# A change to a kernel

A Trainium2 kernel in Tile. Each change is traced through the code before it is run; then its result is given, and at the end why.

## The inputs

From the reference program:

~~~python
kernel_name = 'mk_xattn_ffn_d1_seqx_r4_3297f5'
~~~

The reference program's inputs, by name, type and shape:

~~~text
x: float32 [32, 256, 256]
ctx_1024: float32 [32, 77, 256]
L0_xattn_Wq: float32 [256, 256]
L0_xattn_bq: float32 [256]
L0_xattn_Wk: float32 [256, 256]
L0_xattn_bk: float32 [256]
L0_xattn_Wv: float32 [256, 256]
L0_xattn_bv: float32 [256]
L0_xattn_Wo: float32 [256, 256]
L0_xattn_bo: float32 [256]
L0_ffn_w1_w: float32 [1024, 256]
L0_ffn_w1_s: float32 [1024]
L0_ffn_w2_w: float32 [1024, 256]
L0_ffn_w2_s: float32 [1024]
L0_ffn_h1_w: float32 [1024, 1024]
L0_ffn_h1_s: float32 [1024]
L0_ffn_h2_w: float32 [1024, 1024]
L0_ffn_h2_s: float32 [1024]
L0_ffn_w3_w: float32 [256, 1024]
L0_ffn_w3_s: float32 [256]
~~~

## The kernel

This version passes the check below.

~~~python
import numpy as np
from contextlib import ExitStack
import concourse.bass as bass
import concourse.tile as tile
from concourse import mybir
from concourse.masks import make_identity
from concourse._compat import with_exitstack
F32 = mybir.dt.float32
F32R = mybir.dt.float32r
AF = mybir.ActivationFunctionType
ALU = mybir.AluOpType
AX = mybir.AxisListType
PSUM = bass.MemoryType.PSUM
DRAM = bass.MemoryType.DRAM
B, T, D, NKEY, H, HD, DH = 32, 256, 256, 77, 8, 32, 1024
P = 128
KT = B * NKEY
GB = 4
NG = GB * NKEY
HK = H * NKEY
HG = HK // 2
NC = 5
EPS = 1e-5
SCALE = 1.0 / float(np.sqrt(HD))
S1, S2, SH1, SH2, BQ, BK, BV = 0, 8, 16, 24, 32, 34, 36
PAIRS = [(0, 0), (1, 0), (2, 0), (2, 1), (3, 1), (4, 1)]
def value_pieces():
    out = []
    for h in range(H):
        at, end = h * NKEY, (h + 1) * NKEY
        while at < end:
            c = at // P
            n = min(end, (c + 1) * P) - at
            out.append((PAIRS.index((c, h // 4)), at - c * P, n, h, at - h * NKEY))
            at += n
    return out
def f32(ap):
    return ap.bitcast(F32)
@with_exitstack
def xattn_ffn(ctx: ExitStack, tc: tile.TileContext, x, yT, wqT, wkT, wvT, woT,
              w1T, w2T, h1T, h2T, w3T, vecs, rows, mask, out):
    nc = tc.nc
    const = ctx.enter_context(tc.tile_pool(name="const", bufs=1))
    dram = ctx.enter_context(tc.tile_pool(name="dram", bufs=1, space=DRAM))
    psf = ctx.enter_context(tc.tile_pool(name="psf", bufs=4, space=PSUM))
    psa = ctx.enter_context(tc.tile_pool(name="psa", bufs=2, space=PSUM))
    psb = ctx.enter_context(tc.tile_pool(name="psb", bufs=1, space=PSUM))
    ident = const.tile([P, P], F32, name="ident")
    make_identity(nc, ident)
    vec = const.tile([P, 38], F32, name="vec")
    nc.sync.dma_start(vec, vecs)
    row = const.tile([P, 2, D], F32, name="row")
    nc.sync.dma_start(row, rows.rearrange("p (a d) -> p a d", a=2))
    msk = const.tile([P, NKEY], F32, name="msk")
    nc.sync.dma_start(msk, mask)
    nhalf = const.tile([P, 2], F32, name="nhalf")
    nc.gpsimd.memset(nhalf, -0.5)
    kd = dram.tile([P, 4, KT], F32, name="kd")
    vd = dram.tile([NKEY, B, 2, D], F32, name="vd")
    def split_weight(pool, stage, src, name):
        st = stage.tile([P, 2, D], F32, name=f"st_{name}", tag="stw")
        nc.sync.dma_start(st, src.rearrange("(k p) n -> p k n", p=P))
        w = pool.tile([P, 2, 2, D], F32R, name=name)
        nc.scalar.copy(w[:, 0], st)
        nc.vector.tensor_sub(w[:, 1], st, f32(w[:, 0]))
        return w
    with tc.tile_pool(name="kvw", bufs=1) as kvw, tc.tile_pool(name="kv", bufs=2) as kv, tc.tile_pool(name="wst", bufs=2) as wst:
        wq = split_weight(const, wst, wqT, "wq")
        wo = split_weight(const, wst, woT, "wo")
        wk = split_weight(kvw, wst, wkT, "wk")
        wv = split_weight(kvw, wst, wvT, "wv")
        for q in range(B // GB):
            y = kv.tile([P, 2, NG], F32, tag="y", name=f"y{q}")
            nc.sync.dma_start(y, yT[:, q * NG:(q + 1) * NG].rearrange("(k p) n -> p k n", p=P))
            yr = kv.tile([P, 2, 2, NG], F32R, tag="yr", name=f"yr{q}")
            nc.scalar.copy(yr[:, 0], y)
            nc.vector.tensor_sub(yr[:, 1], y, f32(yr[:, 0]))
            kr = kv.tile([P, 2, 2, NG], F32R, tag="kr", name=f"kr{q}")
            for g in range(2):
                pk = psa.tile([P, 512], F32, tag="a", name=f"pk{q}_{g}")
                n = 0
                for k in range(2):
                    for (a, b) in ((0, 0), (0, 1), (1, 0)):
                        nc.tensor.matmul(pk[:, :NG], lhsT=wk[:, a, k, g * P:(g + 1) * P], rhs=yr[:, b, k],
                                         start=n == 0, stop=n == 5)
                        n += 1
                bk = vec[:, BK + g:BK + g + 1]
                nc.scalar.activation(kr[:, g, 0], pk[:, :NG], AF.Identity, bias=bk)
                nc.vector.scalar_tensor_tensor(kr[:, g, 1], pk[:, :NG], bk, f32(kr[:, g, 0]), ALU.add, ALU.subtract)
            nc.sync.dma_start(kd[:, :, q * NG:(q + 1) * NG], f32(kr.rearrange("p g s n -> p (g s) n")))
            vr = kv.tile([NKEY, GB, 2, D], F32R, tag="vr", name=f"vr{q}")
            for i in range(GB):
                pv = psf.tile([P, 512], F32, tag="f", name=f"pv{q}_{i}")
                n = 0
                for k in range(2):
                    for (a, b) in ((0, 0), (0, 1), (1, 0)):
                        nc.tensor.matmul(pv[:NKEY, :D], lhsT=yr[:, a, k, i * NKEY:(i + 1) * NKEY], rhs=wv[:, b, k],
                                         start=n == 0, stop=n == 5)
                        n += 1
                nc.scalar.copy(vr[:, i, 0], pv[:NKEY, :D])
                nc.vector.tensor_sub(vr[:, i, 1], pv[:NKEY, :D], f32(vr[:, i, 0]))
            nc.sync.dma_start(vd[:, q * GB:(q + 1) * GB], f32(vr))
    wf = {}
    for name, src, kk, n in (("w1", w1T, 2, DH), ("w2", w2T, 2, DH), ("h1", h1T, 8, DH), ("h2", h2T, 8, DH), ("w3", w3T, 8, D)):
        w = const.tile([P, kk, n], F32R, name=name)
        step = max(1, 1024 // n)
        for k in range(0, kk, step):
            nc.gpsimd.dma_start(w[:, k:k + step], src[k * P:(k + step) * P].rearrange("(k p) n -> p k n", p=P))
        wf[name] = w
    NB = 1
    kbs = [const.tile([P, 2, 2, 4, NKEY], F32R, name=f"kb{i}") for i in range(NB)]
    vbs = [const.tile([P, 6, 2, P], F32R, name=f"vb{i}") for i in range(NB)]
    pbs = [const.tile([P, NC * P], F32, name=f"pb{i}") for i in range(2)]
    for t in kbs + vbs:
        nc.gpsimd.memset(f32(t), 0.0)
    for t in pbs:
        nc.gpsimd.memset(t[:, HK:], 0.0)
    w1p = ctx.enter_context(tc.tile_pool(name="work1", bufs=1))
    w2p = ctx.enter_context(tc.tile_pool(name="work2", bufs=2))
    w3p = ctx.enter_context(tc.tile_pool(name="work3", bufs=3))
    def load(b):
        kb, vb = kbs[b % NB], vbs[b % NB]
        xt = w2p.tile([P, 2, D], F32, tag="x", name=f"x{b}")
        nc.sync.dma_start(xt, x[b * T:(b + 1) * T].rearrange("(t p) d -> p t d", p=P))
        for j in range(4):
            r = slice(j * HD, (j + 1) * HD)
            nc.sync.dma_start(f32(kb[r, :, :, j].rearrange("p g s n -> p (g s) n")), kd[r, :, b * NKEY:(b + 1) * NKEY])
        for (p, r0, n, h, k0) in value_pieces():
            nc.sync.dma_start(f32(vb[r0:r0 + n, p, :, (h % 4) * HD:(h % 4 + 1) * HD]), vd[k0:k0 + n, b, :, h * HD:(h + 1) * HD])
        return xt, kb, vb
    def layernorm_T(src, b, what):
        st = w2p.tile([P, 2, 6], F32, tag="st", name=f"st{what}{b}")
        mv = w2p.tile([P, 2, 2], F32, tag="mv", name=f"mv{what}{b}")
        for t in range(2):
            nc.vector.bn_stats(st[:, t], src[:, t])
        for t in range(2):
            nc.vector.bn_aggr(mv[:, t], st[:, t])
        ve = w2p.tile([P, 2], F32, tag="ve", name=f"ve{what}{b}")
        nc.vector.tensor_scalar_add(ve, mv[:, :, 1], EPS)
        rs = w2p.tile([P, 2], F32, tag="rs", name=f"rs{what}{b}")
        nc.gpsimd.tensor_tensor(rs, ve, nhalf, ALU.pow)
        xn = w1p.tile([P, 2, D], F32, tag="xn", name=f"xn{what}{b}")
        for t in range(2):
            nc.vector.tensor_scalar(xn[:, t], src[:, t], mv[:, t, 0:1], rs[:, t:t + 1], ALU.subtract, ALU.mult)
        yield
        ps = psa.tile([P, 2, T], F32, tag="a", name=f"pt{what}{b}")
        for k in range(2):
            for t in range(2):
                nc.tensor.transpose(ps[:, k, t * P:(t + 1) * P], xn[:, t, k * P:(k + 1) * P], ident)
        xr = w1p.tile([P, 2, 2, T], F32R, tag=f"xr{what}", name=f"xr{what}{b}")
        nc.scalar.copy(xr[:, 0], ps)
        nc.vector.tensor_sub(xr[:, 1], ps, f32(xr[:, 0]))
        yield
        return xr
    def attention(b, loaded, res):
        xt, kb, vb = loaded
        xr = yield from layernorm_T(xt, b, "a")
        nc.gpsimd.tensor_tensor(xt, xt, row[:, 0:1].to_broadcast([P, 2, D]), ALU.add)
        pq = psa.tile([P, 2, T], F32, tag="a", name=f"pq{b}")
        for g in range(2):
            n = 0
            for k in range(2):
                for (a, c) in ((0, 0), (0, 1), (1, 0)):
                    nc.tensor.matmul(pq[:, g], lhsT=wq[:, a, k, g * P:(g + 1) * P], rhs=xr[:, c, k], start=n == 0, stop=n == 5)
                    n += 1
        qr = w1p.tile([P, 2, 2, T], F32R, tag="qr", name=f"qr{b}")
        for g in range(2):
            bq = vec[:, BQ + g:BQ + g + 1]
            nc.scalar.activation(qr[:, 0, g], pq[:, g], AF.Identity, bias=bq)
            nc.vector.scalar_tensor_tensor(qr[:, 1, g], pq[:, g], bq, f32(qr[:, 0, g]), ALU.add, ALU.subtract)
        yield
        pr = w1p.tile([P, 2, NC, T], F32R, tag="pr", name=f"pr{b}")
        for t in range(2):
            tt = slice(t * P, (t + 1) * P)
            pl = psb.tile([P, 2, 512], F32, tag="b", name=f"pl{b}_{t}")
            for g in range(2):
                for n, (a, c) in enumerate(((0, 0), (0, 1), (1, 0))):
                    nc.tensor.matmul(pl[:, g, :HG], lhsT=qr[:, a, g, tt], rhs=kb[:, g, c].rearrange("p h n -> p (h n)"),
                                     start=n == 0, stop=n == 2)
            lv = pl[:, :, :HG].rearrange("p g (h n) -> p g h n", n=NKEY)
            s = w2p.tile([P, H, NKEY], F32, tag="s", name=f"s{b}_{t}")
            sv = s.rearrange("p (g h) n -> p g h n", g=2)
            mx = w2p.tile([P, H], F32, tag="mx", name=f"mx{b}_{t}")
            src = lv
            if t == 0:
                for g in range(2):
                    nc.vector.tensor_add(sv[:, g], lv[:, g], msk.unsqueeze(1).to_broadcast([P, 4, NKEY]))
                src = sv
            nc.vector.tensor_reduce(mx.rearrange("p (g h) -> p g h", g=2), src, AX.X, ALU.max)
            for g in range(2):
                nc.vector.tensor_sub(sv[:, g], src[:, g], mx[:, g * 4:(g + 1) * 4].unsqueeze(2).to_broadcast([P, 4, NKEY]))
            nc.scalar.activation(s, s, AF.Exp, scale=SCALE)
            sm = w2p.tile([P, H], F32, tag="sm", name=f"sm{b}_{t}")
            nc.vector.tensor_reduce(sm, s, AX.X, ALU.add)
            nc.vector.reciprocal(sm, sm)
            pb = pbs[t]
            nc.vector.tensor_mul(pb[:, :HK].rearrange("p (h n) -> p h n", n=NKEY), s, sm.unsqueeze(2).to_broadcast([P, H, NKEY]))
            yield
            pp = psb.tile([P, 8, P], F32, tag="b", name=f"pp{b}_{t}")
            for c in range(NC):
                nc.tensor.transpose(pp[:, c], pb[:, c * P:(c + 1) * P], ident)
            nc.scalar.copy(pr[:, 0, :, tt], pp[:, :NC])
            nc.vector.tensor_sub(pr[:, 1, :, tt], pp[:, :NC], f32(pr[:, 0, :, tt]))
            yield
        pc = psa.tile([P, 2, T], F32, tag="a", name=f"pc{b}")
        for g in range(2):
            n = 0
            for p, (c, gg) in enumerate(PAIRS):
                if gg != g:
                    continue
                for (a, e) in ((0, 0), (0, 1), (1, 0)):
                    nc.tensor.matmul(pc[:, g], lhsT=vb[:, p, a], rhs=pr[:, e, c], start=n == 0, stop=n == 8)
                    n += 1
        cr = w1p.tile([P, 2, 2, T], F32R, tag="cr", name=f"cr{b}")
        for g in range(2):
            bv = vec[:, BV + g:BV + g + 1]
            nc.scalar.activation(cr[:, 0, g], pc[:, g], AF.Identity, bias=bv)
            nc.vector.scalar_tensor_tensor(cr[:, 1, g], pc[:, g], bv, f32(cr[:, 0, g]), ALU.add, ALU.subtract)
        yield
        po = psa.tile([P, 2, D], F32, tag="a", name=f"po{b}")
        for t in range(2):
            n = 0
            for g in range(2):
                for (a, c) in ((0, 0), (0, 1), (1, 0)):
                    nc.tensor.matmul(po[:, t], lhsT=cr[:, a, g, t * P:(t + 1) * P], rhs=wo[:, c, g], start=n == 0, stop=n == 5)
                    n += 1
        x1 = w2p.tile([P, 2, D], F32, tag="x1", name=f"x1_{b}")
        nc.vector.tensor_add(x1, po, xt)
        x2r = yield from layernorm_T(x1, b, "f")
        res[b] = (x1, x2r)
    def split(h, tag, b, m):
        r = w1p.tile([P, 2, 2, T], F32R, tag=tag, name=f"{tag}_{b}", bufs=1)
        nc.scalar.copy(r[:, 0], h)
        nc.vector.tensor_sub(r[:, 1], h, f32(r[:, 0]))
        return r
    def group(ps, w, m, acts, nk, at=(0, None)):
        for k in range(nk):
            if not (at[0] <= k < (nk if at[1] is None else at[1])):
                continue
            for e in range(2):
                nc.tensor.matmul(ps, lhsT=w[:, k, m * P:(m + 1) * P], rhs=acts(e, k), start=k == 0 and e == 0, stop=k == nk - 1 and e == 1)
    def hidden(b, name, w, sv, acts):
        outs = []
        prev = None
        for mm in range(4):
            ps = psf.tile([P, 2, T], F32, tag="f", name=f"p{name}{b}_{mm}")
            for i in range(2):
                group(ps[:, i], w, 2 * mm + i, acts, 8)
            h = w3p.tile([P, 2, T], F32, tag="h", name=f"h{name}{b}_{mm}")
            for i in range(2):
                m = 2 * mm + i
                nc.scalar.activation(h[:, i], ps[:, i], AF.Gelu, scale=vec[:, sv + m:sv + m + 1])
            outs.append(split(h, f"r{name}{mm}", b, mm))
            yield
        return outs
    def ffn(b, res):
        x1, x2r = res.pop(b)
        a1 = []
        for mm in range(4):
            pg = psf.tile([P, 2, T], F32, tag="f", name=f"pg{b}_{mm}")
            pu = psf.tile([P, 2, T], F32, tag="f", name=f"pu{b}_{mm}")
            for i in range(2):
                group(pg[:, i], wf["w1"], 2 * mm + i, lambda e, k: x2r[:, e, k], 2)
            for i in range(2):
                group(pu[:, i], wf["w2"], 2 * mm + i, lambda e, k: x2r[:, e, k], 2)
            sg = w2p.tile([P, 2, T], F32, tag="sg", name=f"sg{b}_{mm}")
            h = w3p.tile([P, 2, T], F32, tag="h", name=f"h0{b}_{mm}")
            for i in range(2):
                m = 2 * mm + i
                nc.scalar.activation(sg[:, i], pg[:, i], AF.Silu, scale=vec[:, S1 + m:S1 + m + 1])
                nc.vector.scalar_tensor_tensor(h[:, i], pu[:, i], vec[:, S2 + m:S2 + m + 1], sg[:, i], ALU.mult, ALU.mult)
            a1.append(split(h, f"rA{mm}", b, mm))
            yield
        a2 = yield from hidden(b, "B", wf["h1"], SH1, lambda e, k: a1[k // 2][:, e, k % 2])
        a3 = yield from hidden(b, "A", wf["h2"], SH2, lambda e, k: a2[k // 2][:, e, k % 2])
        ps = psf.tile([P, 2, D], F32, tag="f", name=f"po3{b}")
        for t in range(2):
            for k in range(8):
                for e in range(2):
                    nc.tensor.matmul(ps[:, t], lhsT=a3[k // 2][:, e, k % 2, t * P:(t + 1) * P], rhs=wf["w3"][:, k],
                                     start=k == 0 and e == 0, stop=k == 7 and e == 1)
        o = w1p.tile([P, 2, D], F32, tag="o", name=f"o{b}")
        nc.vector.tensor_mul(o, ps, row[:, 1:2].to_broadcast([P, 2, D]))
        nc.gpsimd.tensor_tensor(o, o, x1, ALU.add)
        nc.sync.dma_start(out[b * T:(b + 1) * T].rearrange("(t p) d -> p t d", p=P), o)
        yield
    res = {}
    loaded = {0: load(0)}
    for _ in attention(0, loaded.pop(0), res):
        pass
    for b in range(B):
        att = None
        if b + 1 < B:
            loaded[b + 1] = load(b + 1)
            att = attention(b + 1, loaded.pop(b + 1), res)
        for _ in ffn(b, res):
            if att is not None:
                next(att, None)
        if att is not None:
            for _ in att:
                pass
_INS = ["x", "yT", "wqT", "wkT", "wvT", "woT", "w1T", "w2T", "h1T", "h2T", "w3T", "vecs", "rows", "mask"]
def kernel(x, ctx_1024, L0_xattn_Wq, L0_xattn_bq, L0_xattn_Wk, L0_xattn_bk, L0_xattn_Wv, L0_xattn_bv,
           L0_xattn_Wo, L0_xattn_bo, L0_ffn_w1_w, L0_ffn_w1_s, L0_ffn_w2_w, L0_ffn_w2_s, L0_ffn_h1_w,
           L0_ffn_h1_s, L0_ffn_h2_w, L0_ffn_h2_s, L0_ffn_w3_w, L0_ffn_w3_s):
    import concourse.bacc as bacc
    from concourse.bass_utils import run_bass_kernel_spmd
    c = np.ascontiguousarray
    tr = lambda w: c(np.asarray(w).T)
    col = lambda v: np.asarray(v).reshape(-1, P).T
    q, j = np.arange(P)[:, None], np.arange(NKEY)[None, :]
    arrays = {
        "x": c(np.asarray(x).reshape(B * T, D)),
        "yT": tr(np.asarray(ctx_1024).reshape(KT, D)),
        "wqT": tr(L0_xattn_Wq), "wkT": tr(L0_xattn_Wk), "wvT": tr(L0_xattn_Wv), "woT": tr(L0_xattn_Wo),
        "w1T": tr(L0_ffn_w1_w), "w2T": tr(L0_ffn_w2_w), "h1T": tr(L0_ffn_h1_w), "h2T": tr(L0_ffn_h2_w), "w3T": tr(L0_ffn_w3_w),
        "vecs": c(np.concatenate([col(v) for v in (L0_ffn_w1_s, L0_ffn_w2_s, L0_ffn_h1_s, L0_ffn_h2_s,
                                                   L0_xattn_bq, L0_xattn_bk, L0_xattn_bv)], axis=1)),
        "rows": c(np.broadcast_to(np.concatenate([np.asarray(L0_xattn_bo), np.asarray(L0_ffn_w3_s)])[None], (P, 2 * D))),
        "mask": np.where(j <= q, 0.0, -1e38).astype(np.float32),
    }
    nc = bacc.Bacc("TRN2", target_bir_lowering=False, num_devices=1)
    args = [nc.dram_tensor(f"in_{n}", arrays[n].shape, mybir.dt.from_np(arrays[n].dtype), kind="ExternalInput").ap() for n in _INS]
    args.append(nc.dram_tensor("out_0", (B * T, D), F32, kind="ExternalOutput").ap())
    with tile.TileContext(nc) as tc:
        xattn_ffn(tc, *args)
    r = run_bass_kernel_spmd(nc, [{f"in_{n}": arrays[n] for n in _INS}], core_ids=[0])
    return r.results[0]["out_0"].reshape(B, T, D)
~~~

## The check

Each version is built for the chip and then run in the instruction-level simulator with its race detector on. The run must end, and the outputs must be finite and agree with the reference within bounds. A version can fail by a data race, a semaphore race, a deadlock, NaN or inf, wrong values, a read of memory that it has not written, or a refusal by the build. The simulator fills memory that was never written with NaN and refuses most reads of bytes that still belong to an earlier tile. Tile gives a tile its slot at its first write; tiles of one tag take their slots in the order in which the code first writes them, while other ready work may be reordered; a deadlock over slots is found when the kernel is built. The race detector takes semaphore waits and drains, with what follows from them, as order. Queue order serves between TensorE's matmuls and transposes, except in the row-tile case below; on another engine it does not order a compute instruction's write after an earlier compute instruction's read, whatever the distance. It also counts as data races, when nothing orders them, two engines on one PSUM bank and 32-partition quadrant, reads included; two matmuls from different row tiles of one tiling mode into one bank and quadrant; and two Pool instructions in which different Q7 cores both read or both write the same 16 partitions, the cores being counted from each operand's start partition. A wait on an engine's compute instruction covers its earlier compute instructions. Most reads of SBUF or PSUM bytes last written under another tensor's name are refused, padding included.

## Change 1, to the kernel above

~~~diff
--- before.py
+++ after.py
@@ -4,7 +4,6 @@
 import concourse.tile as tile
 from concourse import mybir
 from concourse.masks import make_identity
-from concourse._compat import with_exitstack
 F32 = mybir.dt.float32
 F32R = mybir.dt.float32r
 AF = mybir.ActivationFunctionType
@@ -20,6 +19,7 @@
 HK = H * NKEY
 HG = HK // 2
 NC = 5
+NCHECK = 22
 EPS = 1e-5
 SCALE = 1.0 / float(np.sqrt(HD))
 S1, S2, SH1, SH2, BQ, BK, BV = 0, 8, 16, 24, 32, 34, 36
@@ -36,141 +36,119 @@
     return out
 def f32(ap):
     return ap.bitcast(F32)
-@with_exitstack
-def xattn_ffn(ctx: ExitStack, tc: tile.TileContext, x, yT, wqT, wkT, wvT, woT,
-              w1T, w2T, h1T, h2T, w3T, vecs, rows, mask, out):
+def xattn_ffn(tc: tile.TileContext, x, yT, wqT, wkT, wvT, woT, w1T, w2T, h1T, h2T, w3T, vecs, rows, mask, out):
     nc = tc.nc
-    const = ctx.enter_context(tc.tile_pool(name="const", bufs=1))
-    dram = ctx.enter_context(tc.tile_pool(name="dram", bufs=1, space=DRAM))
-    psf = ctx.enter_context(tc.tile_pool(name="psf", bufs=4, space=PSUM))
-    psa = ctx.enter_context(tc.tile_pool(name="psa", bufs=2, space=PSUM))
-    psb = ctx.enter_context(tc.tile_pool(name="psb", bufs=1, space=PSUM))
+    whole = ExitStack()
+    const = whole.enter_context(tc.tile_pool(name="const", bufs=1))
+    dram = whole.enter_context(tc.tile_pool(name="dram", bufs=1, space=DRAM))
     ident = const.tile([P, P], F32, name="ident")
     make_identity(nc, ident)
     vec = const.tile([P, 38], F32, name="vec")
     nc.sync.dma_start(vec, vecs)
     row = const.tile([P, 2, D], F32, name="row")
-    nc.sync.dma_start(row, rows.rearrange("p (a d) -> p a d", a=2))
-    msk = const.tile([P, NKEY], F32, name="msk")
-    nc.sync.dma_start(msk, mask)
     nhalf = const.tile([P, 2], F32, name="nhalf")
     nc.gpsimd.memset(nhalf, -0.5)
+    ones = const.tile([P, P], F32, name="ones")
+    nc.gpsimd.memset(ones, 1.0)
+    inexact = const.tile([P, NCHECK], F32, name="inexact")
+    nc.gpsimd.memset(inexact, 0.0)
     kd = dram.tile([P, 4, KT], F32, name="kd")
     vd = dram.tile([NKEY, B, 2, D], F32, name="vd")
-    def split_weight(pool, stage, src, name):
-        st = stage.tile([P, 2, D], F32, name=f"st_{name}", tag="stw")
-        nc.sync.dma_start(st, src.rearrange("(k p) n -> p k n", p=P))
-        w = pool.tile([P, 2, 2, D], F32R, name=name)
-        nc.scalar.copy(w[:, 0], st)
-        nc.vector.tensor_sub(w[:, 1], st, f32(w[:, 0]))
-        return w
-    with tc.tile_pool(name="kvw", bufs=1) as kvw, tc.tile_pool(name="kv", bufs=2) as kv, tc.tile_pool(name="wst", bufs=2) as wst:
-        wq = split_weight(const, wst, wqT, "wq")
-        wo = split_weight(const, wst, woT, "wo")
-        wk = split_weight(kvw, wst, wkT, "wk")
-        wv = split_weight(kvw, wst, wvT, "wv")
-        for q in range(B // GB):
-            y = kv.tile([P, 2, NG], F32, tag="y", name=f"y{q}")
-            nc.sync.dma_start(y, yT[:, q * NG:(q + 1) * NG].rearrange("(k p) n -> p k n", p=P))
-            yr = kv.tile([P, 2, 2, NG], F32R, tag="yr", name=f"yr{q}")
-            nc.scalar.copy(yr[:, 0], y)
-            nc.vector.tensor_sub(yr[:, 1], y, f32(yr[:, 0]))
-            kr = kv.tile([P, 2, 2, NG], F32R, tag="kr", name=f"kr{q}")
-            for g in range(2):
-                pk = psa.tile([P, 512], F32, tag="a", name=f"pk{q}_{g}")
-                n = 0
-                for k in range(2):
-                    for (a, b) in ((0, 0), (0, 1), (1, 0)):
-                        nc.tensor.matmul(pk[:, :NG], lhsT=wk[:, a, k, g * P:(g + 1) * P], rhs=yr[:, b, k],
-                                         start=n == 0, stop=n == 5)
-                        n += 1
-                bk = vec[:, BK + g:BK + g + 1]
-                nc.scalar.activation(kr[:, g, 0], pk[:, :NG], AF.Identity, bias=bk)
-                nc.vector.scalar_tensor_tensor(kr[:, g, 1], pk[:, :NG], bk, f32(kr[:, g, 0]), ALU.add, ALU.subtract)
-            nc.sync.dma_start(kd[:, :, q * NG:(q + 1) * NG], f32(kr.rearrange("p g s n -> p (g s) n")))
-            vr = kv.tile([NKEY, GB, 2, D], F32R, tag="vr", name=f"vr{q}")
-            for i in range(GB):
-                pv = psf.tile([P, 512], F32, tag="f", name=f"pv{q}_{i}")
-                n = 0
-                for k in range(2):
-                    for (a, b) in ((0, 0), (0, 1), (1, 0)):
-                        nc.tensor.matmul(pv[:NKEY, :D], lhsT=yr[:, a, k, i * NKEY:(i + 1) * NKEY], rhs=wv[:, b, k],
-                                         start=n == 0, stop=n == 5)
-                        n += 1
-                nc.scalar.copy(vr[:, i, 0], pv[:NKEY, :D])
-                nc.vector.tensor_sub(vr[:, i, 1], pv[:NKEY, :D], f32(vr[:, i, 0]))
-            nc.sync.dma_start(vd[:, q * GB:(q + 1) * GB], f32(vr))
-    wf = {}
-    for name, src, kk, n in (("w1", w1T, 2, DH), ("w2", w2T, 2, DH), ("h1", h1T, 8, DH), ("h2", h2T, 8, DH), ("w3", w3T, 8, D)):
-        w = const.tile([P, kk, n], F32R, name=name)
-        step = max(1, 1024 // n)
-        for k in range(0, kk, step):
-            nc.gpsimd.dma_start(w[:, k:k + step], src[k * P:(k + step) * P].rearrange("(k p) n -> p k n", p=P))
-        wf[name] = w
-    NB = 1
-    kbs = [const.tile([P, 2, 2, 4, NKEY], F32R, name=f"kb{i}") for i in range(NB)]
-    vbs = [const.tile([P, 6, 2, P], F32R, name=f"vb{i}") for i in range(NB)]
-    pbs = [const.tile([P, NC * P], F32, name=f"pb{i}") for i in range(2)]
-    for t in kbs + vbs:
-        nc.gpsimd.memset(f32(t), 0.0)
-    for t in pbs:
-        nc.gpsimd.memset(t[:, HK:], 0.0)
-    w1p = ctx.enter_context(tc.tile_pool(name="work1", bufs=1))
-    w2p = ctx.enter_context(tc.tile_pool(name="work2", bufs=2))
-    w3p = ctx.enter_context(tc.tile_pool(name="work3", bufs=3))
-    def load(b):
-        kb, vb = kbs[b % NB], vbs[b % NB]
-        xt = w2p.tile([P, 2, D], F32, tag="x", name=f"x{b}")
-        nc.sync.dma_start(xt, x[b * T:(b + 1) * T].rearrange("(t p) d -> p t d", p=P))
-        for j in range(4):
-            r = slice(j * HD, (j + 1) * HD)
-            nc.sync.dma_start(f32(kb[r, :, :, j].rearrange("p g s n -> p (g s) n")), kd[r, :, b * NKEY:(b + 1) * NKEY])
-        for (p, r0, n, h, k0) in value_pieces():
-            nc.sync.dma_start(f32(vb[r0:r0 + n, p, :, (h % 4) * HD:(h % 4 + 1) * HD]), vd[k0:k0 + n, b, :, h * HD:(h + 1) * HD])
-        return xt, kb, vb
-    def layernorm_T(src, b, what):
-        st = w2p.tile([P, 2, 6], F32, tag="st", name=f"st{what}{b}")
-        mv = w2p.tile([P, 2, 2], F32, tag="mv", name=f"mv{what}{b}")
+    x1d = dram.tile([B * T, D], F32, name="x1d")
+    sources = (("w1", w1T, 2, DH), ("w2", w2T, 2, DH), ("h1", h1T, 8, DH), ("h2", h2T, 8, DH), ("w3", w3T, 8, D))
+    def norm_rows(pool, src, name):
+        st = pool.tile([P, 2, 6], F32, tag="st", name=f"st{name}")
+        mv = pool.tile([P, 2, 2], F32, tag="mv", name=f"mv{name}")
         for t in range(2):
             nc.vector.bn_stats(st[:, t], src[:, t])
         for t in range(2):
             nc.vector.bn_aggr(mv[:, t], st[:, t])
-        ve = w2p.tile([P, 2], F32, tag="ve", name=f"ve{what}{b}")
+        ve = pool.tile([P, 2], F32, tag="ve", name=f"ve{name}")
         nc.vector.tensor_scalar_add(ve, mv[:, :, 1], EPS)
-        rs = w2p.tile([P, 2], F32, tag="rs", name=f"rs{what}{b}")
+        rs = pool.tile([P, 2], F32, tag="rs", name=f"rs{name}")
         nc.gpsimd.tensor_tensor(rs, ve, nhalf, ALU.pow)
-        xn = w1p.tile([P, 2, D], F32, tag="xn", name=f"xn{what}{b}")
+        xn = pool.tile([P, 2, D], F32, tag="xn", name=f"xn{name}")
         for t in range(2):
             nc.vector.tensor_scalar(xn[:, t], src[:, t], mv[:, t, 0:1], rs[:, t:t + 1], ALU.subtract, ALU.mult)
-        yield
-        ps = psa.tile([P, 2, T], F32, tag="a", name=f"pt{what}{b}")
-        for k in range(2):
-            for t in range(2):
-                nc.tensor.transpose(ps[:, k, t * P:(t + 1) * P], xn[:, t, k * P:(k + 1) * P], ident)
-        xr = w1p.tile([P, 2, 2, T], F32R, tag=f"xr{what}", name=f"xr{what}{b}")
-        nc.scalar.copy(xr[:, 0], ps)
-        nc.vector.tensor_sub(xr[:, 1], ps, f32(xr[:, 0]))
-        yield
-        return xr
-    def attention(b, loaded, res):
-        xt, kb, vb = loaded
-        xr = yield from layernorm_T(xt, b, "a")
-        nc.gpsimd.tensor_tensor(xt, xt, row[:, 0:1].to_broadcast([P, 2, D]), ALU.add)
-        pq = psa.tile([P, 2, T], F32, tag="a", name=f"pq{b}")
-        for g in range(2):
-            n = 0
+        return xn
+    def fast_path():
+        es = ExitStack()
+        fast = es.enter_context(tc.tile_pool(name="fast", bufs=1))
+        w1p = es.enter_context(tc.tile_pool(name="work1", bufs=1))
+        w2p = es.enter_context(tc.tile_pool(name="work2", bufs=2))
+        psf = es.enter_context(tc.tile_pool(name="psf", bufs=4, space=PSUM))
+        psa = es.enter_context(tc.tile_pool(name="psa", bufs=2, space=PSUM))
+        psb = es.enter_context(tc.tile_pool(name="psb", bufs=1, space=PSUM))
+        def load_x(b):
+            xt = w2p.tile([P, 2, D], F32, tag="x", name=f"x{b}")
+            nc.sync.dma_start(xt, x[b * T:(b + 1) * T].rearrange("(t p) d -> p t d", p=P))
+            return xt
+        S = {b: {} for b in range(B + 2)}
+        S[0]["x"] = load_x(0)
+        def split_weight(pool, stage, src, name):
+            st = stage.tile([P, 2, D], F32, name=f"st_{name}", tag="stw")
+            nc.sync.dma_start(st, src.rearrange("(k p) n -> p k n", p=P))
+            w = pool.tile([P, 2, 2, D], F32R, name=name)
+            nc.scalar.copy(w[:, 0], st)
+            nc.vector.tensor_sub(w[:, 1], st, f32(w[:, 0]))
+            return w
+        msk = fast.tile([P, NKEY], F32, name="msk")
+        kb = fast.tile([P, 2, 2, 4, NKEY], F32R, name="kb")
+        vb = fast.tile([P, 6, 2, P], F32R, name="vb")
+        pbs = [fast.tile([P, NC * P], F32, name=f"pb{i}") for i in range(2)]
+        for t in (kb, vb):
+            nc.gpsimd.memset(f32(t), 0.0)
+        for t in pbs:
+            nc.gpsimd.memset(t[:, HK:], 0.0)
+        wf = {}
+        for name, src, kk, n in sources:
+            wf[name] = fast.tile([P, kk, n], F32R, name=name)
+        def load_w(name):
+            _, src, kk, n = next(s for s in sources if s[0] == name)
+            step = max(1, 1024 // n)
+            for k in range(0, kk, step):
+                nc.gpsimd.dma_start(wf[name][:, k:k + step], src[k * P:(k + step) * P].rearrange("(k p) n -> p k n", p=P))
+        def load_kv(b):
+            for j in range(4):
+                r = slice(j * HD, (j + 1) * HD)
+                nc.sync.dma_start(f32(kb[r, :, :, j].rearrange("p g s n -> p (g s) n")), kd[r, :, b * NKEY:(b + 1) * NKEY])
+        def load_v(b):
+            for (p, r0, n, h, k0) in value_pieces():
+                nc.sync.dma_start(f32(vb[r0:r0 + n, p, :, (h % 4) * HD:(h % 4 + 1) * HD]), vd[k0:k0 + n, b, :, h * HD:(h + 1) * HD])
+        def transpose_split(xn, name):
+            ps = psa.tile([P, 2, T], F32, tag="a", name=f"pt{name}")
             for k in range(2):
-                for (a, c) in ((0, 0), (0, 1), (1, 0)):
-                    nc.tensor.matmul(pq[:, g], lhsT=wq[:, a, k, g * P:(g + 1) * P], rhs=xr[:, c, k], start=n == 0, stop=n == 5)
-                    n += 1
-        qr = w1p.tile([P, 2, 2, T], F32R, tag="qr", name=f"qr{b}")
-        for g in range(2):
-            bq = vec[:, BQ + g:BQ + g + 1]
-            nc.scalar.activation(qr[:, 0, g], pq[:, g], AF.Identity, bias=bq)
-            nc.vector.scalar_tensor_tensor(qr[:, 1, g], pq[:, g], bq, f32(qr[:, 0, g]), ALU.add, ALU.subtract)
-        yield
-        pr = w1p.tile([P, 2, NC, T], F32R, tag="pr", name=f"pr{b}")
-        for t in range(2):
+                for t in range(2):
+                    nc.tensor.transpose(ps[:, k, t * P:(t + 1) * P], xn[:, t, k * P:(k + 1) * P], ident)
+            xr = w1p.tile([P, 2, 2, T], F32R, tag=f"xr{name[0]}", name=f"xr{name}")
+            nc.scalar.copy(xr[:, 0], ps)
+            nc.vector.tensor_sub(xr[:, 1], ps, f32(xr[:, 0]))
+            return xr
+        def biased_split(ps, col, tag, b):
+            r = w1p.tile([P, 2, 2, T], F32R, tag=tag, name=f"{tag}{b}")
+            for g in range(2):
+                bias = vec[:, col + g:col + g + 1]
+                nc.scalar.activation(r[:, 0, g], ps[:, g], AF.Identity, bias=bias)
+                nc.vector.scalar_tensor_tensor(r[:, 1, g], ps[:, g], bias, f32(r[:, 0, g]), ALU.add, ALU.subtract)
+            return r
+        def a_norm(b):
+            xt = S[b]["x"]
+            S[b]["xn"] = norm_rows(w1p, xt, f"a{b}")
+            nc.gpsimd.tensor_tensor(xt, xt, row[:, 0:1].to_broadcast([P, 2, D]), ALU.add)
+        def a_transpose(b):
+            S[b]["xr"] = transpose_split(S[b].pop("xn"), f"a{b}")
+        def a_query(b):
+            xr = S[b].pop("xr")
+            pq = psa.tile([P, 2, T], F32, tag="a", name=f"pq{b}")
+            for g in range(2):
+                n = 0
+                for k in range(2):
+                    for (a, c) in ((0, 0), (0, 1), (1, 0)):
+                        nc.tensor.matmul(pq[:, g], lhsT=wq[:, a, k, g * P:(g + 1) * P], rhs=xr[:, c, k], start=n == 0, stop=n == 5)
+                        n += 1
+            S[b]["qr"] = biased_split(pq, BQ, "qr", b)
+        def a_logits(b, t):
+            qr = S[b]["qr"]
             tt = slice(t * P, (t + 1) * P)
             pl = psb.tile([P, 2, 512], F32, tag="b", name=f"pl{b}_{t}")
             for g in range(2):
@@ -189,116 +167,233 @@
             nc.vector.tensor_reduce(mx.rearrange("p (g h) -> p g h", g=2), src, AX.X, ALU.max)
             for g in range(2):
                 nc.vector.tensor_sub(sv[:, g], src[:, g], mx[:, g * 4:(g + 1) * 4].unsqueeze(2).to_broadcast([P, 4, NKEY]))
+            S[b][f"s{t}"] = s
+        def a_softmax(b, t):
+            s = S[b].pop(f"s{t}")
             nc.scalar.activation(s, s, AF.Exp, scale=SCALE)
             sm = w2p.tile([P, H], F32, tag="sm", name=f"sm{b}_{t}")
             nc.vector.tensor_reduce(sm, s, AX.X, ALU.add)
             nc.vector.reciprocal(sm, sm)
-            pb = pbs[t]
-            nc.vector.tensor_mul(pb[:, :HK].rearrange("p (h n) -> p h n", n=NKEY), s, sm.unsqueeze(2).to_broadcast([P, H, NKEY]))
-            yield
+            nc.vector.tensor_mul(pbs[t][:, :HK].rearrange("p (h n) -> p h n", n=NKEY), s, sm.unsqueeze(2).to_broadcast([P, H, NKEY]))
+        def a_probs(b, t):
+            if t == 0:
+                S[b]["pr"] = w1p.tile([P, 2, NC, T], F32R, tag="pr", name=f"pr{b}")
+            pr = S[b]["pr"]
+            tt = slice(t * P, (t + 1) * P)
             pp = psb.tile([P, 8, P], F32, tag="b", name=f"pp{b}_{t}")
             for c in range(NC):
-                nc.tensor.transpose(pp[:, c], pb[:, c * P:(c + 1) * P], ident)
+                nc.tensor.transpose(pp[:, c], pbs[t][:, c * P:(c + 1) * P], ident)
             nc.scalar.copy(pr[:, 0, :, tt], pp[:, :NC])
             nc.vector.tensor_sub(pr[:, 1, :, tt], pp[:, :NC], f32(pr[:, 0, :, tt]))
+        def a_values(b):
+            pr = S[b].pop("pr")
+            pc = psa.tile([P, 2, T], F32, tag="a", name=f"pc{b}")
+            for g in range(2):
+                n = 0
+                for p, (c, gg) in enumerate(PAIRS):
+                    if gg != g:
+                        continue
+                    for (a, e) in ((0, 0), (0, 1), (1, 0)):
+                        nc.tensor.matmul(pc[:, g], lhsT=vb[:, p, a], rhs=pr[:, e, c], start=n == 0, stop=n == 8)
+                        n += 1
+            S[b]["cr"] = biased_split(pc, BV, "cr", b)
+        def a_output(b):
+            cr, xt = S[b].pop("cr"), S[b].pop("x")
+            po = psa.tile([P, 2, D], F32, tag="a", name=f"po{b}")
+            for t in range(2):
+                n = 0
+                for g in range(2):
+                    for (a, c) in ((0, 0), (0, 1), (1, 0)):
+                        nc.tensor.matmul(po[:, t], lhsT=cr[:, a, g, t * P:(t + 1) * P], rhs=wo[:, c, g], start=n == 0, stop=n == 5)
+                        n += 1
+            x1 = w2p.tile([P, 2, D], F32, tag="x1", name=f"x1_{b}")
+            nc.vector.tensor_add(x1, po, xt)
+            nc.sync.dma_start(x1d[b * T:(b + 1) * T].rearrange("(t p) d -> p t d", p=P), x1)
+            S[b]["x1"] = x1
+            S[b]["xn"] = norm_rows(w1p, x1, f"f{b}")
+        def a_transpose2(b):
+            S[b]["x2r"] = transpose_split(S[b].pop("xn"), f"f{b}")
+        kvs = ExitStack()
+        kv = kvs.enter_context(tc.tile_pool(name="kv", bufs=2))
+        kvw = kvs.enter_context(tc.tile_pool(name="kvw", bufs=1))
+        wst = kvs.enter_context(tc.tile_pool(name="wst", bufs=2))
+        def load_y(q):
+            y = kv.tile([P, 2, NG], F32, tag="y", name=f"y{q}")
+            nc.sync.dma_start(y, yT[:, q * NG:(q + 1) * NG].rearrange("(k p) n -> p k n", p=P))
+            return y
+        wk = split_weight(kvw, wst, wkT, "wk")
+        ys = {0: load_y(0)}
+        wv = split_weight(kvw, wst, wvT, "wv")
+        wq = split_weight(fast, wst, wqT, "wq")
+        ys[1] = load_y(1)
+        nc.sync.dma_start(msk, mask)
+        nc.sync.dma_start(row, rows.rearrange("p (a d) -> p a d", a=2))
+        wo = split_weight(fast, wst, woT, "wo")
+        for name in ("w1", "w2", "h1", "h2", "w3"):
+            load_w(name)
+        def project(q):
+            y = ys.pop(q) if q in ys else load_y(q)
+            yr = kv.tile([P, 2, 2, NG], F32R, tag="yr", name=f"yr{q}")
+            nc.scalar.copy(yr[:, 0], y)
+            nc.vector.tensor_sub(yr[:, 1], y, f32(yr[:, 0]))
+            kr = kv.tile([P, 2, 2, NG], F32R, tag="kr", name=f"kr{q}")
+            for g in range(2):
+                pk = psf.tile([P, 512], F32, tag="f", name=f"pk{q}_{g}")
+                n = 0
+                for k in range(2):
+                    for (a, b) in ((0, 0), (0, 1), (1, 0)):
+                        nc.tensor.matmul(pk[:, :NG], lhsT=wk[:, a, k, g * P:(g + 1) * P], rhs=yr[:, b, k],
+                                         start=n == 0, stop=n == 5)
+                        n += 1
+                bk = vec[:, BK + g:BK + g + 1]
+                nc.scalar.activation(kr[:, g, 0], pk[:, :NG], AF.Identity, bias=bk)
+                nc.vector.scalar_tensor_tensor(kr[:, g, 1], pk[:, :NG], bk, f32(kr[:, g, 0]), ALU.add, ALU.subtract)
+            nc.sync.dma_start(kd[:, :, q * NG:(q + 1) * NG], f32(kr.rearrange("p g s n -> p (g s) n")))
             yield
-        pc = psa.tile([P, 2, T], F32, tag="a", name=f"pc{b}")
-        for g in range(2):
-            n = 0
-            for p, (c, gg) in enumerate(PAIRS):
-                if gg != g:
-                    continue
-                for (a, e) in ((0, 0), (0, 1), (1, 0)):
-                    nc.tensor.matmul(pc[:, g], lhsT=vb[:, p, a], rhs=pr[:, e, c], start=n == 0, stop=n == 8)
-                    n += 1
-        cr = w1p.tile([P, 2, 2, T], F32R, tag="cr", name=f"cr{b}")
-        for g in range(2):
-            bv = vec[:, BV + g:BV + g + 1]
-            nc.scalar.activation(cr[:, 0, g], pc[:, g], AF.Identity, bias=bv)
-            nc.vector.scalar_tensor_tensor(cr[:, 1, g], pc[:, g], bv, f32(cr[:, 0, g]), ALU.add, ALU.subtract)
+            for i in range(GB):
+                if i % 2 == 0:
+                    vr = kv.tile([NKEY, 2, 2, D], F32R, tag="vr", name=f"vr{q}_{i}")
+                pv = psf.tile([P, 512], F32, tag="f", name=f"pv{q}_{i}")
+                n = 0
+                for k in range(2):
+                    for (a, b) in ((0, 0), (0, 1), (1, 0)):
+                        nc.tensor.matmul(pv[:NKEY, :D], lhsT=yr[:, a, k, i * NKEY:(i + 1) * NKEY], rhs=wv[:, b, k],
+                                         start=n == 0, stop=n == 5)
+                        n += 1
+                nc.scalar.copy(vr[:, i % 2, 0], pv[:NKEY, :D])
+                nc.vector.tensor_sub(vr[:, i % 2, 1], pv[:NKEY, :D], f32(vr[:, i % 2, 0]))
+                if i % 2:
+                    at = q * GB + i - 1
+                    nc.sync.dma_start(vd[:, at:at + 2], f32(vr))
+                    yield
+        def keys_values():
+            for q in range(B // GB):
+                yield from project(q)
+        work = keys_values()
+        first = [(1, a_norm, 0), (1, a_transpose, 0), (1, a_query, 0), (1, load_kv, 0), (0, load_v, 0), (2, a_logits, 0, 0), (1, a_logits, 0, 1), (0, load_kv, 1),
+                 (0, a_softmax, 0, 0), (1, a_softmax, 0, 1), (2, a_probs, 0, 0), (2, a_probs, 0, 1),
+                 (2, a_values, 0), (0, load_v, 1), (2, a_output, 0), (0, a_norm, 1), (1, a_transpose, 1), (1, a_query, 1),
+                 (1, a_transpose2, 0), (1, a_logits, 1, 0)]
+        S[1]["x"] = load_x(1)
+        for n, f, *args in first:
+            for _ in range(n):
+                next(work, None)
+            f(*args)
+        for _ in work:
+            pass
+        kvs.close()
+        ffp = es.enter_context(tc.tile_pool(name="ff1", bufs=1))
+        ff2 = es.enter_context(tc.tile_pool(name="ff2", bufs=2))
+        ff3 = es.enter_context(tc.tile_pool(name="ff3", bufs=3))
+        def split(h, tag, b):
+            r = ffp.tile([P, 2, 2, T], F32R, tag=tag, name=f"{tag}_{b}")
+            nc.scalar.copy(r[:, 0], h)
+            nc.vector.tensor_sub(r[:, 1], h, f32(r[:, 0]))
+            return r
+        def group(ps, w, m, acts, ks, nk):
+            for k in ks:
+                for e in range(2):
+                    nc.tensor.matmul(ps, lhsT=w[:, k, m * P:(m + 1) * P], rhs=acts(e, k), start=k == 0 and e == 0, stop=k == nk - 1 and e == 1)
+        def hidden(b, name, w, sv, acts):
+            outs, ps = [], {}
+            def finish(mm):
+                h = ff3.tile([P, 2, T], F32, tag="h", name=f"h{name}{b}_{mm}")
+                for i in range(2):
+                    m = 2 * mm + i
+                    nc.scalar.activation(h[:, i], ps[mm][:, i], AF.Gelu, scale=vec[:, sv + m:sv + m + 1])
+                outs.append(split(h, f"r{name}{mm}", b))
+            for mm in range(2):
+                ps[mm] = psf.tile([P, 2, T], F32, tag="f", name=f"p{name}{b}_{mm}")
+                group(ps[mm][:, 0], w, 2 * mm, acts, range(6), 8)
+            for mm in range(2):
+                group(ps[mm][:, 0], w, 2 * mm, acts, range(6, 8), 8)
+            yield
+            for mm in range(4):
+                if mm not in ps:
+                    ps[mm] = psf.tile([P, 2, T], F32, tag="f", name=f"p{name}{b}_{mm}")
+                    group(ps[mm][:, 0], w, 2 * mm, acts, range(8), 8)
+                    yield
+                group(ps[mm][:, 1], w, 2 * mm + 1, acts, range(8), 8)
+                finish(mm)
+                yield
+            return outs
+        def ffn(b):
+            x1, x2r = S[b].pop("x1"), S[b].pop("x2r")
+            a1 = []
+            for mm in range(4):
+                pg = psf.tile([P, 2, T], F32, tag="f", name=f"pg{b}_{mm}")
+                pu = psf.tile([P, 2, T], F32, tag="f", name=f"pu{b}_{mm}")
+                for i in range(2):
+                    group(pg[:, i], wf["w1"], 2 * mm + i, lambda e, k: x2r[:, e, k], range(2), 2)
+                for i in range(2):
+                    group(pu[:, i], wf["w2"], 2 * mm + i, lambda e, k: x2r[:, e, k], range(2), 2)
+                sg = ff2.tile([P, 2, T], F32, tag="sg", name=f"sg{b}_{mm}")
+                h = ff3.tile([P, 2, T], F32, tag="h", name=f"h0{b}_{mm}")
+                for i in range(2):
+                    m = 2 * mm + i
+                    nc.scalar.activation(sg[:, i], pg[:, i], AF.Silu, scale=vec[:, S1 + m:S1 + m + 1])
+                    nc.vector.scalar_tensor_tensor(h[:, i], pu[:, i], vec[:, S2 + m:S2 + m + 1], sg[:, i], ALU.mult, ALU.mult)
+                a1.append(split(h, f"rA{mm}", b))
+                yield
+            a2 = yield from hidden(b, "B", wf["h1"], SH1, lambda e, k: a1[k // 2][:, e, k % 2])
+            a3 = yield from hidden(b, "A", wf["h2"], SH2, lambda e, k: a2[k // 2][:, e, k % 2])
+            ps = [psf.tile([P, D], F32, tag="f", name=f"po3{b}_{t}") for t in range(2)]
+            for ks in (range(6), range(6, 8)):
+                for t in range(2):
+                    for k in ks:
+                        for e in range(2):
+                            nc.tensor.matmul(ps[t], lhsT=a3[k // 2][:, e, k % 2, t * P:(t + 1) * P], rhs=wf["w3"][:, k],
+                                             start=k == 0 and e == 0, stop=k == 7 and e == 1)
+            o = ffp.tile([P, 2, D], F32, tag="o", name=f"o{b}")
+            for t in range(2):
+                nc.vector.tensor_mul(o[:, t], ps[t], row[:, 1])
+            nc.gpsimd.tensor_tensor(o, o, x1, ALU.add)
+            nc.sync.dma_start(out[b * T:(b + 1) * T].rearrange("(t p) d -> p t d", p=P), o)
+            yield
+        chunks = [(name, src, k, max(1, 1024 // n), n) for name, src, kk, n in sources for k in range(0, kk, max(1, 1024 // n))]
+        def check_weights(i):
+            name, src, k, step, n = chunks[i]
+            wt = ffp.tile([P, step, n], F32, tag="wt", name=f"wt{i}")
+            nc.sync.dma_start(wt, src[k * P:(k + step) * P].rearrange("(k p) n -> p k n", p=P))
+            ne = ffp.tile([P, step, n], mybir.dt.bfloat16, tag="ne", name=f"ne{i}")
+            nc.vector.scalar_tensor_tensor(ne, wt, 1.0, f32(wf[name][:, k:k + step]), ALU.mult, ALU.not_equal,
+                                           accum_out=inexact[:, i:i + 1])
+        hooks = {
+            0: [(a_logits, 1, 1), (load_kv, 2)],
+            1: [(a_norm, 2)],
+            3: [(a_transpose, 2)],
+            4: [(a_query, 2), (a_softmax, 1, 0), (a_softmax, 1, 1)],
+            7: [(a_probs, 1, 0)],
+            9: [(a_probs, 1, 1)],
+            11: [(a_values, 1), (load_v, 2)],
+            14: [(a_output, 1)],
+            17: [(a_transpose2, 1)],
+            18: [(a_logits, 2, 0)],
+        }
+        for b in range(B):
+            for i, _ in enumerate(run_steps(ffn(b), b, hooks, B)):
+                if i == 0 and b + 2 < B:
+                    S[b + 2]["x"] = load_x(b + 2)
+                if i == 5 and b < len(chunks):
+                    check_weights(b)
+        es.close()
+    def general_path():
+        pass
+    fast_path()
+    general_path()
+    whole.close()
+def run_steps(units, b, hooks, nb):
+    i = 0
+    while True:
+        for f, d, *args in hooks.get(i, ()):
+            if b + d < nb:
+                f(b + d, *args)
+        try:
+            next(units)
+        except StopIteration:
+            return
         yield
-        po = psa.tile([P, 2, D], F32, tag="a", name=f"po{b}")
-        for t in range(2):
-            n = 0
-            for g in range(2):
-                for (a, c) in ((0, 0), (0, 1), (1, 0)):
-                    nc.tensor.matmul(po[:, t], lhsT=cr[:, a, g, t * P:(t + 1) * P], rhs=wo[:, c, g], start=n == 0, stop=n == 5)
-                    n += 1
-        x1 = w2p.tile([P, 2, D], F32, tag="x1", name=f"x1_{b}")
-        nc.vector.tensor_add(x1, po, xt)
-        x2r = yield from layernorm_T(x1, b, "f")
-        res[b] = (x1, x2r)
-    def split(h, tag, b, m):
-        r = w1p.tile([P, 2, 2, T], F32R, tag=tag, name=f"{tag}_{b}", bufs=1)
-        nc.scalar.copy(r[:, 0], h)
-        nc.vector.tensor_sub(r[:, 1], h, f32(r[:, 0]))
-        return r
-    def group(ps, w, m, acts, nk, at=(0, None)):
-        for k in range(nk):
-            if not (at[0] <= k < (nk if at[1] is None else at[1])):
-                continue
-            for e in range(2):
-                nc.tensor.matmul(ps, lhsT=w[:, k, m * P:(m + 1) * P], rhs=acts(e, k), start=k == 0 and e == 0, stop=k == nk - 1 and e == 1)
-    def hidden(b, name, w, sv, acts):
-        outs = []
-        prev = None
-        for mm in range(4):
-            ps = psf.tile([P, 2, T], F32, tag="f", name=f"p{name}{b}_{mm}")
-            for i in range(2):
-                group(ps[:, i], w, 2 * mm + i, acts, 8)
-            h = w3p.tile([P, 2, T], F32, tag="h", name=f"h{name}{b}_{mm}")
-            for i in range(2):
-                m = 2 * mm + i
-                nc.scalar.activation(h[:, i], ps[:, i], AF.Gelu, scale=vec[:, sv + m:sv + m + 1])
-            outs.append(split(h, f"r{name}{mm}", b, mm))
-            yield
-        return outs
-    def ffn(b, res):
-        x1, x2r = res.pop(b)
-        a1 = []
-        for mm in range(4):
-            pg = psf.tile([P, 2, T], F32, tag="f", name=f"pg{b}_{mm}")
-            pu = psf.tile([P, 2, T], F32, tag="f", name=f"pu{b}_{mm}")
-            for i in range(2):
-                group(pg[:, i], wf["w1"], 2 * mm + i, lambda e, k: x2r[:, e, k], 2)
-            for i in range(2):
-                group(pu[:, i], wf["w2"], 2 * mm + i, lambda e, k: x2r[:, e, k], 2)
-            sg = w2p.tile([P, 2, T], F32, tag="sg", name=f"sg{b}_{mm}")
-            h = w3p.tile([P, 2, T], F32, tag="h", name=f"h0{b}_{mm}")
-            for i in range(2):
-                m = 2 * mm + i
-                nc.scalar.activation(sg[:, i], pg[:, i], AF.Silu, scale=vec[:, S1 + m:S1 + m + 1])
-                nc.vector.scalar_tensor_tensor(h[:, i], pu[:, i], vec[:, S2 + m:S2 + m + 1], sg[:, i], ALU.mult, ALU.mult)
-            a1.append(split(h, f"rA{mm}", b, mm))
-            yield
-        a2 = yield from hidden(b, "B", wf["h1"], SH1, lambda e, k: a1[k // 2][:, e, k % 2])
-        a3 = yield from hidden(b, "A", wf["h2"], SH2, lambda e, k: a2[k // 2][:, e, k % 2])
-        ps = psf.tile([P, 2, D], F32, tag="f", name=f"po3{b}")
-        for t in range(2):
-            for k in range(8):
-                for e in range(2):
-                    nc.tensor.matmul(ps[:, t], lhsT=a3[k // 2][:, e, k % 2, t * P:(t + 1) * P], rhs=wf["w3"][:, k],
-                                     start=k == 0 and e == 0, stop=k == 7 and e == 1)
-        o = w1p.tile([P, 2, D], F32, tag="o", name=f"o{b}")
-        nc.vector.tensor_mul(o, ps, row[:, 1:2].to_broadcast([P, 2, D]))
-        nc.gpsimd.tensor_tensor(o, o, x1, ALU.add)
-        nc.sync.dma_start(out[b * T:(b + 1) * T].rearrange("(t p) d -> p t d", p=P), o)
-        yield
-    res = {}
-    loaded = {0: load(0)}
-    for _ in attention(0, loaded.pop(0), res):
-        pass
-    for b in range(B):
-        att = None
-        if b + 1 < B:
-            loaded[b + 1] = load(b + 1)
-            att = attention(b + 1, loaded.pop(b + 1), res)
-        for _ in ffn(b, res):
-            if att is not None:
-                next(att, None)
-        if att is not None:
-            for _ in att:
-                pass
+        i += 1
 _INS = ["x", "yT", "wqT", "wkT", "wvT", "woT", "w1T", "w2T", "h1T", "h2T", "w3T", "vecs", "rows", "mask"]
 def kernel(x, ctx_1024, L0_xattn_Wq, L0_xattn_bq, L0_xattn_Wk, L0_xattn_bk, L0_xattn_Wv, L0_xattn_bv,
            L0_xattn_Wo, L0_xattn_bo, L0_ffn_w1_w, L0_ffn_w1_s, L0_ffn_w2_w, L0_ffn_w2_s, L0_ffn_h1_w,
~~~

### Trace

1. The diff, hunk by hunk.
 - Header: `with_exitstack` is dropped and `NCHECK = 22` is added.
 - `xattn_ffn`: an explicit `whole` stack holds `const` and `dram`. New are `ones`, `inexact` and DRAM `x1d`.
 - `norm_rows(pool, src, name)` replaces the first half of `layernorm_T` (tags st, mv, ve, rs, xn).
 - `fast_path`: pools `fast`, `work1` (bufs=1), `work2` (bufs=2); PSUM pools psf 4, psa 2, psb 1. Attention is cut into stages `a_norm` to `a_transpose2` that share a dict `S`.
 - Projection becomes a generator; `pk` moves to tag "f", and `vr` is halved.
 - The list `first` interleaves projection with attention for batches 0 and 1.
 - FFN pools ff1, ff2, ff3 open after `kvs.close()`. `hidden` issues its groups in a new order, `po3` becomes two tiles, and `check_weights` is new.
 - `hooks` and `run_steps` place attention stages inside `ffn`; `general_path` is empty.

2. PSUM. `psf` takes 4 banks. `psa` takes 2, because [P,2,256] fp32 is 2 KiB. `psb` takes 4 KiB, which is 2 banks. The sum is 8 banks, exactly the size of PSUM. `po3` as [P,256] under tag "f" fits in a slot of that tag.

3. SBUF in the FFN phase, in bytes per partition, small tiles rounded up to 32.
 - `const`: 512+160+2048+32+512+96 = 3360.
 - `fast`: msk 320, kb 4928, vb 6144, pbs 5120, weights 8192+8192+32768+32768+8192 = 90112, wq and wo 8192; total 114816.
 - `work1`: xn 2048, xra, xrf, qr and cr 16384, pr 10240, small 160; total 28832.
 - `work2`: 2*(2048+2464+32+32+2048) = 13248.
 - ff1: 8*4096+2048+4096+2048 = 40960. ff2: 4096. ff3: 6144.
 - The sum is 211456. The Trainium skill's page on SBUF leaves about 208 KiB. It fits with about 1,400 bytes to spare.
 - Projection phase: 160256 + 32832 (kv) + 8192 (kvw) + 4096 (wst) = 205376, which also fits.

4. Count of chunks: w1 2, w2 2, h1 8, h2 8, and w3 with step 4 gives 2. The sum is 22, equal to `NCHECK`, so `inexact[:, i:i + 1]` stays within bounds for i = 0..21. `check_weights` writes bf16 flags to `ne`, but `accum_out` is fp32. Both tensor inputs are in SBUF at partition 0. No illegal operand is visible.

5. Units of `ffn`: 4 for the first layer. Each `hidden` gives 1, then 1, 1, 2, 2 over mm, which is 7. The last stage gives 1. In all 4+14+1 = 19, indices 0..18. The highest hook key is 18, so every hook runs. `load_x(b + 2)` runs in the body for i == 0, before hook 1 calls `a_norm(b+2)`, so `S[b+2]["x"]` exists.

6. Does `load_kv(0)` read `kd` before it is written? `first` advances the work by 1, 1, 1, 1 before it, and unit 1 of `project(0)` issues the `kd` store for batches 0..3. `load_v(0)` comes with 4 units done, and units 2 and 3 have stored `vd[:, 0:4]`. `load_kv(1)` and `load_v(1)` lie in the same q = 0. `load_kv(2)` comes after `for _ in work: pass`. The DRAM tiles carry tracked dependencies. This closes.

7. Shared static tiles. `load_kv(1)` follows both `a_logits` of batch 0, and `load_v(1)` follows `a_values(0)`. In `hooks`, `load_kv(b+2)` follows `a_logits(b+1, 1)`, and `load_v(b+2)` follows `a_values(b+1)`. Code order matches the values needed.

8. Tag "s" with two slots: s0_0 and s0_1, both consumed by `a_softmax` before s1_0 is written. Tag "qr" with one slot: qr1 comes after both logits of batch 0, and qr2 (hook 4) after `a_logits(1, 1)` (hook 0). Tag "b" with one slot: pl, pl, pp, pp, each read within its own stage. These close.

9. Tag "xn" with one slot. It is written by `norm_rows(w1p, ...)`: `xn = pool.tile([P, 2, D], F32, tag="xn", name=f"xn{name}")`, and `w1p` has `bufs=1`. Writers in the prologue: `a_norm(0)` makes xna0, `a_output(0)` makes xnf0, and `a_norm(1)` makes xna1. Readers: `a_transpose(0)` reads xna0, `a_transpose(1)` reads xna1, and `a_transpose2(0)` reads xnf0.
 The end of `first` reads `(2, a_output, 0), (0, a_norm, 1), (1, a_transpose, 1), (1, a_query, 1), (1, a_transpose2, 0)`. So xna1 is first written in code while xnf0 still has a reader further on. Can the scheduler pull that reader forward?

10. The transposes of `a_transpose2(0)` write `ps = psa.tile([P, 2, T], F32, tag="a", name=f"pt{name}")`, here ptf0. The order of first writes on tag "a" in the tail of `first` is pc0, po0, pta1 (`a_transpose(1)`), pq1 (`a_query(1)`), ptf0. Tiles of one tag are first written in that order, so ptf0 cannot be written before pta1 and pq1, whichever of the two slots is free.
 - pta1 is first written by `nc.tensor.transpose(... xn[:, t, ...], ident)`, which reads xna1.
 - xna1 is first written by `nc.vector.tensor_scalar(xn[:, t], ...)` in `a_norm(1)`, which needs the only "xn" slot.
 - That slot belongs to xnf0, whose release depends on all its accessors, the transposes into ptf0 included.
 - Those transposes need ptf0, which must follow pta1.
 The cycle is xna1 → release of xnf0 → ptf0 → pta1 → xna1. Reordering other ready work does not break it: none of these four is ever ready.

11. Could xnf0 be released sooner? Its only reader is `S[b]["x2r"] = transpose_split(S[b].pop("xn"), f"f{b}")` in `a_transpose2`. The dict entries differ (`S[0]["xn"]` and `S[1]["xn"]`), so the Python side runs without error, but both tiles come from the same tag and pool. The previous version finished `layernorm_T(x1, b, "f")` within one `attention` generator before the next batch's `xn`, so the overlap is new.

12. Steady state, for comparison. In `ffn(0)`: `a_norm(2)` at hook 1, `a_transpose(2)` at 3, `a_output(1)` at 14, `a_transpose2(1)` at 17. Each `xn` is read before the next is written. The cycle exists only in the prologue, but there it is met on every schedule.

13. Other places. `x1` with two slots: x1_0 is held until the output of `ffn(0)`, x1_1 is written at hook 14, and x1_2 comes only in `ffn(1)`. `rA` is reused by the second hidden layer only after `a1` is consumed by the first. `x1d` is written and never read; `ones` has no reader either, and neither does harm.

14. Weighing. Space, bounds, DRAM order and the hooks close. The certain fault is the single "xn" slot held by xnf0 while xna1 must be written, tied to the order of tag "a". The forecast is a slot deadlock, found while the kernel is built. A trace-time refusal of the `accum_out` form would come earlier, but nothing printed points to one.

Verdict before the run: it deadlocks (chance of passing: 4 in 100).

### Result

The version deadlocked.

~~~text
DeadlockException: Deadlock detected!
Tile xna1_704 (needed by I-705, InstTensorScalarPtr from kernel.py::72) is waiting for a slot of tag 'xn' of pool 'work1' (bufs=1); all of that tag's slots are held by xnf0_691.
Tile x3_1616 (needed by I-1617, InstDMACopy from kernel.py::84) is waiting for a slot of tag 'x' of pool 'work2' (bufs=2); all of that tag's slots are held by x1_168, x2_981.
Tile mva2_984 (needed by I-987, InstBNStatsAggregate from kernel.py::65) is waiting for a slot of tag 'mv' of pool 'work1' (bufs=1); all of that tag's slots are held by mva1_695.
If the tiles on a line above must be live at the same time, raise bufs= for their tag or give some of them another tag.
  line 420, in kernel: with tile.TileContext(nc) as tc:
~~~

## Trying a fix

Step 10 found this cycle: `xna1_704` waits in `work1` for the only "xn" slot, held by `xnf0_691`; the `x3_1616` and `mva2_984` waits follow behind it. The repair must issue `a_transpose2` of batch 0 before `a_norm` of batch 1, since SBUF lacks room for a second "xn" slot.

~~~diff
--- before.py
+++ after.py
@@ -273,6 +273,6 @@
         first = [(1, a_norm, 0), (1, a_transpose, 0), (1, a_query, 0), (1, load_kv, 0), (0, load_v, 0), (2, a_logits, 0, 0), (1, a_logits, 0, 1), (0, load_kv, 1),
                  (0, a_softmax, 0, 0), (1, a_softmax, 0, 1), (2, a_probs, 0, 0), (2, a_probs, 0, 1),
-                 (2, a_values, 0), (0, load_v, 1), (2, a_output, 0), (0, a_norm, 1), (1, a_transpose, 1), (1, a_query, 1),
-                 (1, a_transpose2, 0), (1, a_logits, 1, 0)]
+                 (2, a_values, 0), (0, load_v, 1), (2, a_output, 0), (1, a_transpose2, 0), (0, a_norm, 1), (1, a_transpose, 1), (1, a_query, 1),
+                 (1, a_logits, 1, 0)]
         S[1]["x"] = load_x(1)
         for n, f, *args in first:
~~~

Tag "a" now runs pc0, po0, ptf0, pta1, pq1, so xnf0 is read and released before xna1 takes the slot. The result of `a_transpose2` waits in its own tag "xrf" until `ffn(0)`, and xrf1 comes only at hook 17. No tile grows, so space stays at 211456 bytes. The hooks already read each "xn" before the next. The remaining risk is a hidden fault, such as the `accum_out` form in `check_weights`, which has not yet run. Chance of passing: 88 in 100.

The patched version passed the check.

The pass confirms that the new order of `first` builds and computes right values; it was not run on a chip. This cures the fault. It gives up placing batch 1's norm, transpose and query stages between `a_output(0)` and `a_transpose2(0)`. The try's "must issue `a_transpose2` of batch 0 before `a_norm` of batch 1" is too strict: by the order rule, placing it before `a_transpose(1)` also breaks the cycle, though no run tested that.

## Why change 1 failed

First writes of one tag keep code order, and a slot is free only after the last use of the tile in it. So a reader that alone can free a slot must not have its own output tile queued behind work that needs that slot. Before the change, `layernorm_T` wrote its normalized tile and issued the transposes that read it within one generator, and the next batch's generator came later, so this order held by itself.

On a chip. The build stops while the instructions are being ordered, so no program exists and nothing reaches a chip.

The trace in hindsight. The forecast was right. Steps 9 and 10 decided it, and they hold. Step 12's claim that the steady state is free of the cycle is borne out by the pass of the patched version, with `hooks` unchanged. The pass also shows that the memory of step 3 fits and that the `accum_out` form, left open in step 14, is accepted.

To carry over. When a generator is split into stages that interleave two batches, list for each tag its slots, writers and last readers in the new code order, and check that no reader that must free a slot has its own output tile queued behind the write that needs that slot or behind work that depends on that write.
